# A change to a kernel

A Trainium2 kernel in raw Bass. Each change is traced through the code before it is run; then its result is given, and at the end why.

## The inputs

From the reference program:

~~~python
kernel_name = 'mk_rec_standalone_d1_rec_r8_f6aee1'
~~~

The reference program's inputs, by name, type and shape:

~~~text
r_items: int32 [1024, 50]
r_inputs: int32 [1024, 50]
r_alias_inputs: int32 [1024, 50]
L0_rec_item_features: float32 [12501, 128]
L0_rec_adj_row: int32 [150000]
L0_rec_adj_col: int32 [150000]
L0_rec_adj_val: float32 [150000]
L0_rec_emb: float32 [12501, 128]
L0_rec_w_1: float32 [256, 128]
L0_rec_w_2: float32 [128, 1]
L0_rec_glu1_w: float32 [128, 128]
L0_rec_glu1_b: float32 [128]
L0_rec_glu2_w: float32 [128, 128]
~~~

## The kernel

This version passes the check below. Parts that the changes do not touch are left out, as marked.

~~~python
from contextlib import ExitStack
import numpy as np
import concourse.bass as bass
from concourse import mybir
F32 = mybir.dt.float32
BF16 = mybir.dt.bfloat16
F16 = mybir.dt.float16
I32 = mybir.dt.int32
ALU = mybir.AluOpType
ACT = mybir.ActivationFunctionType
AX = mybir.AxisListType
P = 128
N, D = 12501, 128
E = 150000
EP = 125
EC = E // EP
R = 256
NB = -(-N // R)
NBLK = NB * R // P
FULL, LAST = N // P, N % P
GS = 8
SUB = 10
SC = GS * SUB
CHUNKS = [80, 160, 320, 320, 320]
assert sum(CHUNKS) == EC
W = 4
RING = 4
PW = 5
ROUND = W * RING
PTURN = PW * RING
CAPS = [-(-((EP * c + NB * (P - 1)) // P) // ROUND) * ROUND for c in CHUNKS]
CMAX, CAPMAX = max(CHUNKS), max(CAPS)
TILES = sum(CAPS)
TPAD = TILES + ROUND
TILE0 = [sum(CAPS[:k]) for k in range(len(CAPS) + 1)]
COL0 = [sum(CHUNKS[:k]) for k in range(len(CHUNKS) + 1)]
K = len(CHUNKS)
MID = CAPMAX // 2
LO = 11
COLBITS = 14
QT = -(-CAPMAX // P)
B, L = 1024, 50
ST = B // P
OBW = 512
OB = -(-N // OBW)
OG = 5
SG = 4
SGS = [(l, min(SG, L - l)) for l in range(0, L, SG)]
NG = len(SGS)
GL = 10
PIECES = 7
TR = NBLK // SG
W_K, EPS = 12.0, 1e-12
assert OB == 5 * OG and NBLK % PIECES == 0 and ST % 2 == 0
def sub_units(n):
    return n // SC
def build(nc, x, out):
    ctx = ExitStack()
    with ctx:
        def sb(name, shape, dt):
            return ctx.enter_context(nc.sbuf_tensor(name, shape, dt))
        def sem(name):
            return ctx.enter_context(nc.semaphore(name))
        WORDS = 48640
        arena = sb("arena", [P, WORDS], F32)
        top = [0]
        def view(words, shape, dt, at=None, parts=P):
            start = top[0] if at is None else at
            if at is None:
                top[0] += words
            assert start + words <= WORDS, (start, words)
            v = arena[0:parts, start:start + words]
            if dt is not F32:
                v = v.bitcast(dt)
            names = " ".join("abcd"[:len(shape)])
            sizes = {"abcd"[n]: s for n, s in enumerate(shape)}
            if len(shape) > 1:
                v = v.rearrange(f"p ({names}) -> p {names}", **sizes)
            return v
        ACCW = NBLK * D
        acc = view(ACCW, [ACCW], F32)[:, 0:NBLK * D]
        low = top[0]
        rows = view(EC, [EC], I32)
        cols = view(EC, [EC], I32)
        vals = view(EC, [EC], F32)
        lo, hi, v1, v2, v3, qf, tf, t0, t1, pk = (view(CMAX, [CMAX], F32 if n < 7 else I32) for n in range(10))
        r1 = view(CMAX, [CMAX], F32)
        binb = view(CMAX // 2, [CMAX], BF16)
        vb = view(CMAX // 2, [CMAX], BF16)
        oh = view(CMAX * NB // 2, [CMAX, NB], BF16)
        GMAX = CMAX // GS
        before = view(SC * NB // 2, [SUB, GS, NB], BF16)
        cnt_w = NB * GMAX
        cnt_at = top[0]
        top[0] += cnt_w
        inc_at = top[0]
        top[0] += cnt_w
        picked = view(2 * GS * NB, [2, GS, NB], F32)
        rst_at = top[0]
        oht = view(2 * PW * CAPMAX // 2, [2, PW, CAPMAX], BF16)
        ohq = view(2 * PW * P // 2, [2, PW, P], BF16)
        ohi = view(2 * PW * 2 * P // 2, [2, PW, 2 * P], F16)
        ohv = view(2 * PW * 3 * P // 2, [2, PW, 3 * P], BF16)
        high = top[0]
        idx_s = view(TPAD, [TPAD], I32)
        row_s = view(TPAD, [TPAD], F32)
        val_s = view(TPAD, [TPAD], F32)
        gath = view(RING * W * D, [RING, W, D], F32)
        hot = view(2 * W * R, [2, W, R], F32)
        total = view(ACCW, [ACCW], F32, at=low)
        seq = [view(L * D, [L, D], F32, at=a) for a in (0, low + ACCW)]
        stage = view(2 * OG * OBW, [2, OG * OBW], F32, at=L * D)
        nh_at = low + ACCW + L * D
        nh = view(L * P, [L * P], F32, at=nh_at)
        items_i, alias_i, inputs_i = (view(ST * L, [ST, L], I32, at=nh_at + n * ST * L) for n in range(3))
        wrap = view(ST * L, [ST, L], F32, at=nh_at + 3 * ST * L)
        top[0] = nh_at + L * P
        items_f = view(ST * L, [ST, L], F32)
        alias_f = view(ST * L, [ST, L], F32)
# ... lines 120 to 123 left out
        top[0] = high
# ... lines 125 to 153 left out
        iota_q = sb("iota_q", [P, P], BF16)
# ... lines 155 to 159 left out
        ones_b = sb("ones_b", [P, P], BF16)
        zero_b = sb("zero_b", [P, P], BF16)
        ones_f = sb("ones_f", [P, P], F32)
        def bank(name):
            return ctx.enter_context(nc.psum_tensor(name, [P, 512], F32))
        ps_idx, ps_val = bank("ps_idx"), bank("ps_val")
        ps_rank = [bank("ps_rank0"), bank("ps_rank1")]
        ps_app = [ctx.enter_context(nc.psum_tensor(f"ps_app{n}", [P, W, R], F32)) for n in range(2)]
        s_rows, s_cols, s_vals = sem("rows_in"), sem("cols_in"), sem("vals_in")
        s_const = sem("constants_made")
        s_cz = sem("constants_cleared")
        s_dve = sem("vector_step")
        s_oh = sem("bins_onehot")
        s_ct = sem("group_counts")
        s_ctc = sem("group_counts_copied")
        s_cum = sem("prefix_counts")
        s_binof = sem("bin_of_tile")
        s_row1 = sem("bin_row_turned")
        s_tab = sem("bin_table_stored")
        s_before = sem("before_in_group")
        s_rank = sem("ranks_summed")
        s_pick = sem("ranks_picked")
        s_pd = sem("perm_onehots")
        s_pa = sem("perm_values")
        s_pm = sem("perm_matmuls")
        s_pz = sem("perm_banks_done")
        s_ev = sem("perm_banks_read")
        s_idx = sem("indices_in_ring")
        s_g = [sem(f"gathered{n}") for n in range(RING)]
        s_hot = sem("rows_onehot")
        s_mm = sem("tile_products")
        s_add = sem("halves_added")
# ... lines 192 to 232 left out
        h1 = nc.dram_tensor("h1_rows", [NBLK * P, D], F32, kind="Internal").ap()
        comb = nc.dram_tensor("combined_rows", [NBLK * P, D], F32, kind="Internal").ap()
# ... lines 235 to 238 left out
        ps_score = [ps_app[1][:, 2 * n:2 * n + 2, :].rearrange("p a b -> p (a b)") for n in range(2)]
        def wait(eng, s, value):
            if not isinstance(value, int) or value > 0:
                eng.wait_ge(s, value)
        def session_steps(eng, step):
            step(0, 0, None)
            with eng.Fori(0, (ST - 2) // 2) as i:
                step(2 * i + 1, 1, (i, 0))
                step(2 * i + 2, 0, (i, 1))
            step(ST - 1, 1, ((ST - 2) // 2, 0))
        LASTC = ((ST - 1) // 2, 1)
        def score_block(c, j):
            i, par = c
            n = OB * par + j
            return n % 2, OB * i + n // 2 + 1, j * OBW, min(OBW, N - j * OBW)
        def evacuate_scores(eng, mine, c, j):
# ... lines 255 to 262 left out
            dst = stage[:, m % 2, (j % OG) * OBW:(j % OG) * OBW + w]
            scale = rsc[:, par:par + 1]
            if mine:
                ins = eng.activation(dst, ps_score[b][:, 0:w], ACT.Copy, scale=scale)
            else:
                ins = eng.tensor_scalar(dst, ps_score[b][:, 0:w], scale, None, ALU.mult)
            ins.then_inc(s_scev[b], 1)
        halves = [c // W for c in CAPS]
        units = [c // PW for c in CHUNKS]
        phases = halves + [TILES // W]
        idx_base = [sum(phases[:n]) + RING * n for n in range(K + 2)]
        hot_base = [sum(phases[:n]) + 2 * n for n in range(K + 2)]
        mm_base = [sum(phases[:n]) for n in range(K + 2)]
        unit_base = [sum(units[:n]) for n in range(K + 1)]
        subs = [c // SC for c in CHUNKS]
        sub_base = [sum(subs[:n]) for n in range(K + 1)]
        block = ctx.enter_context(nc.Block())
        def loop(eng, count, body, start=0):
            if count > start:
                with eng.Fori(start, count) as i:
                    body(i)
        def merged(eng, k, apply_turn, perm_turn):
            a = CAPS[k] // ROUND
            p = CHUNKS[k + 1] // PTURN if k + 1 < K else 0
            both = min(a, p)
            def two(i):
                for h in range(RING):
                    apply_turn(k, i, h)
                    perm_turn(k + 1, i, h)
            loop(eng, both, two)
            loop(eng, a, lambda i: [apply_turn(k, i, h) for h in range(RING)], both)
            loop(eng, p, lambda i: [perm_turn(k + 1, i, h) for h in range(RING)], both)
        @block.sync
        def _(sp):
            sp.dma_start(rows[0:EP, :], x["row"].rearrange("(p j) -> p j", p=EP)).then_inc(s_rows, 16)
            sp.dma_start(cols[0:EP, :], x["col"].rearrange("(p j) -> p j", p=EP)).then_inc(s_cols, 16)
            sp.dma_start(vals[0:EP, :], x["val"].rearrange("(p j) -> p j", p=EP)).then_inc(s_vals, 16)
            for t, src in ((w1a, x["w1"][0:P, :]), (w1b, x["w1"][P:2 * P, :]), (g1, x["g1"]), (g2, x["g2"]),
                           (pos, x["emb"][0:L, :]), (w2, x["w2"])):
                sp.dma_start(t[:], src).then_inc(s_w, 16)
            sp.dma_start(gb[:], x["gb"].rearrange("(p a) -> p a", a=1)).then_inc(s_w, 16)
            def load_table(dst, src, s):
                v = dst.rearrange("p (b d) -> p b d", d=D)
                sp.dma_start(v[:, 0:FULL, :], src[0:FULL * P, :].rearrange("(b p) d -> p b d", p=P)).then_inc(s, 16)
                sp.dma_start(v[0:LAST, FULL, :], src[FULL * P:N, :]).then_inc(s, 16)
            sp.wait_ge(s_sorted, 1)
            load_table(total, x["emb"], s_emb)
            for dst, src in ((items_i, "items"), (alias_i, "alias"), (inputs_i, "inputs")):
                sp.dma_start(dst, x[src].rearrange("(t p) l -> p t l", p=P)).then_inc(s_ids, 16)
            sp.wait_ge(s_h1, 1)
            sp.dma_start(h1.rearrange("(b p) d -> p b d", p=P),
                         acc.rearrange("p (b d) -> p b d", d=D)).then_inc(s_h1w, 16)
            sp.wait_ge(s_h1w, 16)
            sp.wait_ge(s_total, 1)
            load_table(acc, x["feat"], s_feat)
            comb_v = comb.rearrange("(b p) d -> p b d", p=P)
            for q in range(PIECES):
                w = NBLK // PIECES
                sp.wait_ge(s_comb, q + 1)
                sp.dma_start(comb_v[:, q * w:q * w + w, :],
                             acc[:, q * w * D:(q + 1) * w * D].rearrange("p (b d) -> p b d", d=D)).then_inc(s_combw, 16)
            sp.sem_inc(s_free, 2)
            def store_scores(c):
                i, par = c
                for q in range(OB // OG):
                    m = OG * par + q
                    j = q * OG + OG - 1
                    n = OB * par + j
                    sp.wait_ge(s_scev[0], OB * i + n // 2 + 1)
                    sp.sem_inc(s_staged, 1)
                    sp.wait_ge(s_scev[1], OB * i + (n + 1) // 2)
                    sp.sem_inc(s_staged, 1)
                    w = min(OG * OBW, N - q * OG * OBW)
                    sp.dma_start(out[bass.ds((2 * i + par) * P, P), q * OG * OBW:q * OG * OBW + w],
                                 stage[:, m % 2, 0:w]).then_inc(s_out[m % 2], 16)
                    sp.wait_ge(s_out[m % 2], 16 * (OG * i + m // 2 + 1))
                    sp.sem_inc(s_free, 1)
            with sp.Fori(0, ST // 2) as i:
                store_scores((i, 0))
                store_scores((i, 1))
        @block.gpsimd
        def _(pool):
            kw = dict(allow_small_or_imprecise_dtypes=True)
            pool.iota(iota_bin[:], [[1, NB]], base=0, channel_multiplier=0, **kw).then_inc(s_const, 1)
            pool.iota(iota_q[:], [[1, P]], base=0, channel_multiplier=0, **kw).then_inc(s_const, 1)
            pool.iota(iota_t[:], [[1, CAPMAX]], base=-MID, channel_multiplier=0, **kw).then_inc(s_const, 1)
            pool.iota(iota_r[:], [[1, R]], base=0, channel_multiplier=0, **kw).then_inc(s_const, 1)
            pool.iota(iota_tq[:], [[P, QT]], base=0, channel_multiplier=1, **kw).then_inc(s_const, 1)
            pool.memset(ones_b[:], 1.0).then_inc(s_cz, 1)
            pool.memset(ones_f[:], 1.0).then_inc(s_cz, 1)
            pool.memset(zero_b[:], 0.0).then_inc(s_cz, 1)
            pool.memset(ident[:], 0.0).then_inc(s_cz, 1)
            pool.wait_ge(s_cz, 4)
            pool.affine_select(out=ident[:], in_=ident[:], compare_op=ALU.not_equal, fill=1.0,
                               base=0, pattern=[[-1, P]], channel_multiplier=1).then_inc(s_const, 1)
            pool.affine_select(out=below[:], in_=ones_b[:], compare_op=ALU.is_ge, fill=0.0,
                               base=-1, pattern=[[1, P]], channel_multiplier=-1).then_inc(s_const, 1)
            for k in range(K + 1):
                table = x["emb"] if k < K else h1
                if k == K:
                    pool.wait_ge(s_h1w, 16)
                def turn(i):
                    for h in range(RING):
                        pool.wait_ge(s_idx, idx_base[k] + i * RING + h + 1)
                        pool.sem_inc(s_cz, 1)
                        for u in range(W):
                            n = h * W + u
                            pool.indirect_dma_start(
                                out=gath[:, h, u, :], out_offset=None, in_=table[:, :],
                                in_offset=bass.IndirectOffsetOnAxis(ap=iring[:, n:n + 1], axis=0),
                            ).then_inc(s_g[h], 16)
                loop(pool, phases[k] // RING, turn)
            pool.wait_ge(s_combw, 16 * PIECES)
            with pool.Fori(0, ST // 2) as i:
                for par in range(2):
                    pool.wait_ge(s_sidx, 2 * i + par + 1)
                    pool.sem_inc(s_cz, 1)
                    for l in range(L):
                        pool.indirect_dma_start(
                            out=seq[par][:, l, :], out_offset=None, in_=comb[:, :],
                            in_offset=bass.IndirectOffsetOnAxis(ap=idx50[:, par, l:l + 1], axis=0),
                        ).then_inc(s_seq[par][l // GL], 16)
        CONSTS = 7
        @block.vector
        def _(dve):
            steps = [0]
            def link(ins):
                steps[0] = steps[0] + 1
                ins.then_inc(s_dve, 1)
                dve.wait_ge(s_dve, steps[0])
            def counted_loop(count, per, body):
                start = steps[0]
                with dve.Fori(0, count) as i:
                    steps[0] = start + i * per
                    body(i)
                steps[0] = start + count * per
            def prep(k):
                c, at = CHUNKS[k], slice(COL0[k], COL0[k + 1])
                e = slice(0, EP)
                if k == 0:
                    dve.wait_ge(s_rows, 16)
                link(dve.tensor_scalar(t0[e, 0:c], rows[e, at], 8, None, ALU.arith_shift_right))
                dve.tensor_copy(binb[e, 0:c], t0[e, 0:c])
                link(dve.tensor_scalar(t1[e, 0:c], rows[e, at], R - 1, None, ALU.bitwise_and))
                if k == 0:
                    dve.wait_ge(s_cols, 16)
                link(dve.scalar_tensor_tensor(out=pk[e, 0:c], in0=t1[e, 0:c], scalar=float(1 << COLBITS),
                                              in1=cols[e, at], op0=ALU.mult, op1=ALU.add))
                link(dve.tensor_scalar(t0[e, 0:c], pk[e, 0:c], (1 << LO) - 1, None, ALU.bitwise_and))
                link(dve.tensor_scalar(t1[e, 0:c], pk[e, 0:c], LO, None, ALU.arith_shift_right))
                dve.tensor_scalar(lo[e, 0:c], t0[e, 0:c], 1.0 / 64, None, ALU.mult)
                dve.tensor_scalar(hi[e, 0:c], t1[e, 0:c], float(1 << LO) / 64, None, ALU.mult)
                if k == 0:
                    dve.wait_ge(s_vals, 16)
                link(dve.tensor_copy(vb[e, 0:c], vals[e, at]))
                dve.tensor_copy(v1[e, 0:c], vb[e, 0:c])
                link(dve.tensor_tensor(r1[e, 0:c], vals[e, at], vb[e, 0:c], ALU.subtract))
                link(dve.tensor_copy(vb[e, 0:c], r1[e, 0:c]))
                dve.tensor_copy(v2[e, 0:c], vb[e, 0:c])
                link(dve.tensor_tensor(v3[e, 0:c], r1[e, 0:c], vb[e, 0:c], ALU.subtract))
            def rank(k):
                c, e = CHUNKS[k], slice(0, EP)
                G = c // GS
                cnt = view(cnt_w, [cnt_w], F32, at=cnt_at)[:, 0:NB * G]
                inc = view(cnt_w, [cnt_w], F32, at=inc_at)[:, 0:NB * G]
                rst = view(cnt_w, [cnt_w], F32, at=rst_at)[:, 0:NB * G]
                cnt3, inc3, rst3 = (v.rearrange("p (b g) -> p b g", g=G) for v in (cnt, inc, rst))
                def onehot(i):
                    at = bass.ds(i * SC, SC)
                    dve.tensor_tensor(oh[e, at, :], binb[e, at].unsqueeze(2).to_broadcast([EP, SC, NB]),
                                      iota_bin[e, :].unsqueeze(1).to_broadcast([EP, SC, NB]),
                                      ALU.is_equal).then_inc(s_oh, 1)
                loop(dve, subs[k], onehot)
                link(dve.memset(rst, 1.0))
                link(dve.memset(rst3[:, :, 0:1], 0.0))
                dve.wait_ge(s_ctc, 1 + sub_base[k + 1])
                link(dve.tensor_tensor_scan(inc, rst, cnt, 0.0, ALU.mult, ALU.add))
                link(dve.tensor_scalar(tiles_i[:].unsqueeze(2), inc3[:, :, G - 1:G], float(P - 1), None, ALU.add))
                link(dve.tensor_scalar(tiles_i[:], tiles_i[:], 7, None, ALU.arith_shift_right))
                link(dve.tensor_copy(tiles_f[:], tiles_i[:]))
                link(dve.tensor_tensor_scan(tiles_inc[:], ones_f[:, 0:NB], tiles_f[:], 0.0, ALU.mult, ALU.add))
                link(dve.tensor_tensor(base[:], tiles_inc[:], tiles_f[:], ALU.subtract))
                link(dve.tensor_scalar(base[:], base[:], float(P), None, ALU.mult))
                link(dve.tensor_tensor(inc, inc, cnt, ALU.subtract))
                dve.tensor_tensor(cnt3, inc3, base[:].unsqueeze(2).to_broadcast([P, NB, G]),
                                  ALU.add).then_inc(s_cum, 1)
                link(dve.tensor_tensor(past[:], iota_tq[:].unsqueeze(2).to_broadcast([P, QT, NB - 1]),
                                       tiles_inc[:, 0:NB - 1].unsqueeze(1).to_broadcast([P, QT, NB - 1]),
                                       ALU.is_ge))
                link(dve.tensor_reduce(bin_of[:], past[:], AX.X, ALU.add))
                dve.tensor_scalar(bin_of[:], bin_of[:], float(R), None, ALU.mult).then_inc(s_binof, 1)
                dve.wait_ge(s_row1, k + 1)
                dve.tensor_copy(tab[0:1, TILE0[k]:TILE0[k + 1]], ps_rank[1][0:1, 0:CAPS[k]]).then_inc(s_tab, 1)
                link(dve.memset(before[e, :, 0, :], 0.0))
                def sub_batch(i):
                    for s in range(1, GS):
                        ins = dve.tensor_tensor(before[e, :, s, :], before[e, :, s - 1, :],
                                                oh[e, bass.ds(i * SC, SC), :].rearrange(
                                                    "p (g s) b -> p g s b", s=GS)[:, :, s - 1, :], ALU.add)
                        if s < GS - 1:
                            link(ins)
                    ins.then_inc(s_before, 1)
                    for g in range(SUB):
                        n = g % 2
                        dve.wait_ge(s_rank, sub_base[k] * SUB + i * SUB + g + 1)
                        ins = dve.tensor_tensor(
                            picked[e, n], ps_rank[n][e, 0:GS * NB].rearrange("p (s b) -> p s b", b=NB),
                            oh[e, bass.ds(i * SC + g * GS, GS), :], ALU.mult)
                        ins.then_inc(s_pick, 1)
                        dve.wait_ge(s_pick, 2 + sub_base[k] * SUB + i * SUB + g + 1)
                        dve.tensor_reduce(r1[e, bass.ds(i * SC + g * GS, GS)], picked[e, n], AX.X, ALU.add)
                counted_loop(subs[k], GS - 2, sub_batch)
                link(dve.memset(picked[0:1, 0, 0, 0:1], 0.0))
                link(dve.tensor_copy(pk[e, 0:c], r1[e, 0:c]))
                link(dve.tensor_scalar(t0[e, 0:c], pk[e, 0:c], 7, None, ALU.arith_shift_right))
                link(dve.tensor_scalar(t1[e, 0:c], pk[e, 0:c], P - 1, None, ALU.bitwise_and))
                dve.tensor_scalar(tf[e, 0:c], t0[e, 0:c], float(-MID), None, ALU.add)
                link(dve.tensor_copy(qf[e, 0:c], t1[e, 0:c]))
            def perm_turn(k, i, h):
                e, n, cap = slice(0, EP), h % 2, CAPS[k]
                dve.wait_ge(s_pm, unit_base[k] + i * RING + h + 1)
                for u in range(PW):
                    at = bass.ds(i * PTURN + h * PW + u, 1)
                    dve.tensor_scalar(ohq[e, n, u, :], iota_q[e, :], qf[e, at], None, ALU.is_equal)
                    dve.tensor_scalar(ohi[e, n, u, 0:P], iota_q[e, :], qf[e, at], lo[e, at],
                                      ALU.is_equal, ALU.mult)
                    dve.tensor_scalar(ohi[e, n, u, P:2 * P], iota_q[e, :], qf[e, at], hi[e, at],
                                      ALU.is_equal, ALU.mult)
                    ins = dve.tensor_scalar(oht[e, n, u, 0:cap], iota_t[e, 0:cap], tf[e, at], None,
                                            ALU.is_equal)
                ins.then_inc(s_pd, 1)
            def evacuate(k):
                cap, at = CAPS[k], slice(TILE0[k], TILE0[k + 1])
                dve.wait_ge(s_pz, k + 1)
                word = arena[:, cnt_at:cnt_at + cap].bitcast(I32)
                part = arena[:, inc_at:inc_at + cap].bitcast(I32)
                link(dve.tensor_scalar(word, ps_idx[:, 0:cap], 64.0, None, ALU.mult))
                link(dve.tensor_scalar(idx_s[:, at], word, (1 << COLBITS) - 1, None, ALU.bitwise_and))
                link(dve.tensor_scalar(part, word, COLBITS, None, ALU.arith_shift_right))
                link(dve.tensor_copy(row_s[:, at], part))
                link(dve.tensor_copy(val_s[:, at], ps_val[:, 0:cap]))
                link(dve.memset(picked[0:1, 0, 0, 0:1], 0.0))
                dve.sem_inc(s_ev, 1)
            def fill(t, h):
                dve.tensor_copy(iring[:, h * W:h * W + W], idx_s[:, bass.ds(t, W)]).then_inc(s_idx, 1)
            def make_hot(t, n, u):
                at = bass.ds(t, 1)
                return dve.tensor_scalar(hot[:, n, u, :], iota_r[:], row_s[:, at], val_s[:, at],
                                         ALU.is_equal, ALU.mult)
            def start_apply(k):
                first = TILE0[k] if k < K else 0
                if k:
                    dve.wait_ge(s_idx, idx_base[k])
                    dve.wait_ge(s_hot, hot_base[k])
                for h in range(RING):
                    fill(first + h * W, h)
                for n in range(2):
                    for u in range(W):
                        ins = make_hot(first + n * W + u, n, u)
                    ins.then_inc(s_hot, 1)
            regs = [[dve.alloc_register(f"bin_{h}_{u}") for u in range(W)] for h in range(RING)]
            def apply_turn(k, i, h):
# ... lines 525 to 529 left out
                offs = [dve.snap(r, min_val=0, max_val=(NB - 1) * R) for r in regs[h]]
                dve.wait_ge(s_mm, mm_base[k] + i * RING + h + 1)
                fill(t + ROUND, h)
                for u in range(W):
                    part = target(k)[:, bass.ds(offs[u], R)]
                    dve.wait_ge(s_acc, 1 + done + i * ROUND + h * W + u)
                    ins = dve.tensor_tensor(part, part, ps_app[n][:, u, :], ALU.add)
                    ins.then_inc(s_acc, 1)
                    last = make_hot(t + 2 * W + u, n, u)
                last.then_inc(s_hot, 1)
                dve.wait_ge(s_acc, 1 + done + i * ROUND + h * W + W)
                dve.sem_inc(s_add, 1)
            def target(k):
                return acc if k < K else total
            link(dve.memset(acc, 0.0))
            link(dve.memset(idx_s, 0))
            link(dve.memset(row_s, 0.0))
            link(dve.memset(val_s, 0.0))
            link(dve.memset(tab[:], 0))
            dve.sem_inc(s_acc, 1)
            dve.sem_inc(s_add, 2)
            dve.sem_inc(s_pick, 2)
            dve.wait_ge(s_const, CONSTS)
            prep(0)
            rank(0)
            loop(dve, CHUNKS[0] // PTURN, lambda i: [perm_turn(0, i, h) for h in range(RING)])
            evacuate(0)
            for k in range(K):
                start_apply(k)
                if k + 1 < K:
                    prep(k + 1)
                    rank(k + 1)
                else:
                    link(dve.memset(total[:, FULL * D:NBLK * D], 0.0))
                    dve.sem_inc(s_sorted, 1)
                merged(dve, k, apply_turn, perm_turn)
                if k + 1 < K:
                    evacuate(k + 1)
            dve.sem_inc(s_h1, 1)
            dve.wait_ge(s_emb, 32)
            dve.tensor_tensor(total, total, acc, ALU.add).then_inc(s_total, 1)
            dve.wait_ge(s_ids, 48)
            link(dve.tensor_copy(items_f, items_i))
            link(dve.tensor_scalar(wrap, items_f, 0.0, float(N), ALU.is_lt, ALU.mult))
            link(dve.tensor_tensor(items_f, items_f, wrap, ALU.add))
            link(dve.tensor_scalar(items_f, items_f, 0.0, float(N - 1), ALU.max, ALU.min))
            link(dve.tensor_copy(alias_f, alias_i))
# ... lines 577 to 583 left out
            def select(i):
                dve.wait_ge(s_sel, ST * i + 1)
                for t in range(ST):
                    dve.scalar_tensor_tensor(out=scrap[:, t, :], in0=iota_r[:, 0:L], scalar=alias_f[:, t, bass.ds(i, 1)],
                                             in1=items_f[:, t, :], op0=ALU.is_equal, op1=ALU.mult,
                                             accum_out=idx_f[:, t, bass.ds(i, 1)]).then_inc(s_sel, 1)
            loop(dve, L, lambda i: [select(i), [apply_turn(K, i, h) for h in range(RING)]])
            loop(dve, phases[K] // RING, lambda i: [apply_turn(K, i, h) for h in range(RING)], L)
            dve.wait_ge(s_sel, 1 + ST * L)
            dve.wait_ge(s_feat, 32)
            w = NBLK // PIECES * D
            for q in range(PIECES):
                at = slice(q * w, q * w + w)
                dve.scalar_tensor_tensor(out=acc[:, at], in0=total[:, at], scalar=1.0 / 3, in1=acc[:, at],
                                         op0=ALU.mult, op1=ALU.add).then_inc(s_comb, 1)
            def fill_session(t, par):
                dve.tensor_copy(idx50[:, par, :], idx_f[:, t, :] if isinstance(t, int) else
                                idx_f[:, bass.ds(t, 1), :].rearrange("p a l -> p (a l)")).then_inc(s_sidx, 1)
            fill_session(0, 0)
            dve.wait_ge(s_combw, 16 * PIECES)
# ... lines 604 to 608 left out
            total3 = total.rearrange("p (b d) -> p b d", d=D)
            def scale_rows(first, count, n, r):
                wait(dve, s_turned, r - 1)
                dve.tensor_tensor(turn_in[:, n, 0:count, :], total3[:, bass.ds(first, count), :],
                                  row_n[:, bass.ds(first, count)].unsqueeze(2).to_broadcast([P, count, D]),
                                  ALU.mult).then_inc(s_scaled, 1)
            scale_rows(0, SG, 0, 0)
            scale_rows(SG, SG, 1, 1)
            def scale_two(i):
                for n in range(2):
                    scale_rows(i * 2 * SG + n * SG, SG, n, 2 * i + n)
            loop(dve, TR // 2, scale_two, 1)
            scale_rows(TR * SG, NBLK - TR * SG, 0, TR)
            def session(t, par, c):
                for g, (l0, wl) in enumerate(SGS):
                    n = (par * NG + g) % 2
                    dve.wait_ge(s_tr, t * NG + g + 1)
                    wait(dve, s_m1, t * NG + g - 1)
                    dve.tensor_copy(seq_t[:, n, 0:wl * P], ps_turn[n][:, 0:wl * P]).then_inc(s_seqt, 1)
                    for l in range(l0, l0 + wl):
# ... lines 629 to 635 left out
                    if c:
                        for j in (2 * g, 2 * g + 1):
                            if j < OB:
                                evacuate_scores(dve, 0, c, j)
                wait(dve, s_ht, t)
                dve.tensor_scalar(hs_n, hs, cinv[:, bass.ds(t, 1)], None, ALU.mult).then_inc(s_hsn, 1)
                dve.wait_ge(s_bt, t * NG + NG)
                link(dve.tensor_tensor(beta, ps_beta, mask[:, bass.ds(t, 1), :].rearrange("p a l -> p (a l)"), ALU.mult))
# ... lines 644 to 659 left out
                dve.sem_inc(s_rsc, 1)
            per = 2 * L + 1 + 3
            first = steps[0]
            def step(t, par, c):
                steps[0] = first + t * per
                session(t, par, c)
            session_steps(dve, step)
            steps[0] = first + ST * per
            for j in range(OB):
                evacuate_scores(dve, 0, LASTC, j)
        @block.tensor
        def _(pe):
            pe.wait_ge(s_const, CONSTS)
            pe.sem_inc(s_pm, 2)
            pe.wait_ge(s_w, 16 * 7)
            pe.transpose(ps_app[0][:, 0, 0:P], g1[:], ident[:])
            pe.transpose(ps_app[0][:, 0, P:2 * P], g2[:], ident[:])
            pe.transpose(ps_app[0][:, 1, 0:L], pos[:], ident[0:L, 0:L]).then_inc(s_wt, 1)
            pe.wait_ge(s_wtc, 3)
            pe.matmul(ps_app[0][:, 1, L:2 * L], w1a[:], pos_t[:], start=True, stop=True).then_inc(s_wt, 1)
            pe.wait_ge(s_wtc, 4)
            def rank(k):
                c = CHUNKS[k]
                G = c // GS
                cnt3 = view(cnt_w, [cnt_w], F32, at=cnt_at)[:, 0:NB * G].rearrange("p (b g) -> p b g", g=G)
                pe.wait_ge(s_pick, 2 + sub_base[k] * SUB)
                def counts(i):
                    pe.wait_ge(s_oh, sub_base[k] + i + 1)
                    pe.wait_ge(s_ctc, 1 + sub_base[k] + i)
                    o = oh[0:EP, bass.ds(i * SC, SC), :].rearrange("p (g s) b -> p g s b", s=GS)
                    for s in range(GS):
                        ins = pe.matmul(ps_rank[0][:, 0:SUB * NB], ones_b[0:EP, :], o[:, :, s, :],
                                        start=(s == 0), stop=(s == GS - 1))
                    ins.then_inc(s_ct, 1)
                loop(pe, subs[k], counts)
                pe.wait_ge(s_binof, k + 1)
                for q in range(-(-CAPS[k] // P)):
                    w = min(P, CAPS[k] - q * P)
                    ins = pe.matmul(ps_rank[1][0:1, q * P:q * P + w], bin_of[:, q:q + 1], ident[:, 0:w],
                                    start=True, stop=True)
                ins.then_inc(s_row1, 1)
                pe.wait_ge(s_cum, k + 1)
                pe.wait_ge(s_tab, k + 1)
                def sub_batch(i):
                    pe.wait_ge(s_before, sub_base[k] + i + 1)
                    for g in range(SUB):
                        n = g % 2
                        pe.wait_ge(s_pick, sub_base[k] * SUB + i * SUB + g + 1)
                        dst = ps_rank[n][0:EP, 0:GS * NB]
                        pe.matmul(dst, below[0:EP, 0:EP], oh[0:EP, bass.ds(i * SC + g * GS, GS), :],
                                  start=True, stop=False)
                        pe.matmul(dst, ones_b[0:EP, 0:EP], before[0:EP, g, :, :], start=False, stop=False)
                        cum = cnt3[0:1, :, bass.ds(i * SUB + g, 1)].rearrange("p b g -> p g b")
                        pe.matmul(dst, ones_f[0:1, 0:EP], cum.to_broadcast([1, GS, NB]),
                                  start=False, stop=True).then_inc(s_rank, 1)
                loop(pe, subs[k], sub_batch)
            def open_banks(k):
                if k:
                    pe.wait_ge(s_ev, k)
                for b in (ps_idx, ps_val):
                    pe.matmul(b[:, 0:CAPS[k]], zero_b[:, :], iota_t[:, 0:CAPS[k]], start=True, stop=False,
                              skip_group_check=True)
            def perm_turn(k, i, h):
                n, cap = h % 2, CAPS[k]
                pe.wait_ge(s_pa, unit_base[k] + i * RING + h + 1)
                for u in range(PW):
                    o = oht[0:EP, n, u, 0:cap]
                    for m in range(2):
                        pe.matmul(ps_idx[:, 0:cap], ohi[0:EP, n, u, m * P:m * P + P], o,
                                  start=False, stop=False, skip_group_check=True)
                    for m in range(3):
                        ins = pe.matmul(ps_val[:, 0:cap], ohv[0:EP, n, u, m * P:m * P + P], o,
                                        start=False, stop=False, skip_group_check=True)
                ins.then_inc(s_pm, 1)
            def close_banks(k):
                for b in (ps_idx, ps_val):
                    ins = pe.matmul(b[:, 0:CAPS[k]], zero_b[:, :], iota_t[:, 0:CAPS[k]], start=False, stop=True,
                                    skip_group_check=True)
                ins.then_inc(s_pz, 1)
            def apply_turn(k, i, h):
                n = h % 2
                used = mm_base[k] // RING * 64
                pe.wait_ge(s_hot, hot_base[k] + i * RING + h + 1)
                pe.wait_ge(s_g[h], used + i * 64 + 64)
                pe.wait_ge(s_add, mm_base[k] + i * RING + h + 1)
                for u in range(W):
                    for r in range(R // P):
                        ins = pe.matmul(ps_app[n][:, u, r * P:r * P + P], hot[:, n, u, r * P:r * P + P],
                                        gath[:, h, u, :], start=True, stop=True)
                ins.then_inc(s_mm, 1)
# ... lines 750 to 760 left out
            loop(pe, phases[K] // RING, lambda i: [apply_turn(K, i, h) for h in range(RING)])
            def turn_rows(count, n, r):
                pe.wait_ge(s_scaled, r + 1)
                wait(pe, s_norm, r - 1)
                for b in range(count):
                    ins = pe.transpose(ps_turn[n][:, b * P:b * P + P], turn_in[:, n, b, :], ident[:])
                ins.then_inc(s_turned, 1)
# ... lines 768 to 772 left out
            def scores(c, j):
                i, par = c
                b, n, at, w = score_block(c, j)
                if j == 0:
                    pe.wait_ge(s_sstc, 2 * i + par + 1)
                wait(pe, s_scev[b], n - 1)
                pe.matmul(ps_score[b][:, 0:w], sess_t[:, par, :], total[:, at:at + w],
                          start=True, stop=True).then_inc(s_sc[b], 1)
            def session(t, par, c):
                half = t // 2 if isinstance(t, int) else c[0] + (1 - par)
                def hidden(g):
                    l0, wl = SGS[g]
                    pe.wait_ge(s_seqt, t * NG + g + 1)
                    wait(pe, s_psm, t * 2 * NG + g - 1)
                    pe.matmul(ps_hid[g % 2][:, 0:wl * P], w1b[:], seq_t[:, (par * NG + g) % 2, 0:wl * P],
                              start=True, stop=True).then_inc(s_m1, 1)
                for g, (l0, wl) in enumerate(SGS):
                    n = (par * NG + g) % 2
                    wait(pe, s_seqt, t * NG + g - 1)
                    for l in range(l0, l0 + wl):
                        if l % GL == 0:
# ... lines 794 to 806 left out
                def gates(g):
                    l0, wl = SGS[g]
                    pe.wait_ge(s_psm, t * 2 * NG + NG + g + 1)
                    n = (par * NG + g) % 2
                    for l in range(l0, l0 + wl):
                        ins = pe.matmul(ps_beta[:, l:l + 1], gate[:, n, (l - l0) * P:(l - l0 + 1) * P], w2[:],
                                        start=True, stop=True)
                    ins.then_inc(s_bt, 1)
                for g, (l0, wl) in enumerate(SGS):
                    use = NG + g
                    pe.wait_ge(s_psm, t * 2 * NG + max(g + 1, use - 1))
                    dst = ps_hid[use % 2][:, 0:wl * P]
                    pe.matmul(dst, g1_t[:], nh[:, l0 * P:(l0 + wl) * P], start=True, stop=False)
# ... lines 820 to 830 left out
        def _(act):
            act.sem_inc(s_ctc, 1)
            def counts(k):
                G = CHUNKS[k] // GS
                cnt3 = view(cnt_w, [cnt_w], F32, at=cnt_at)[:, 0:NB * G].rearrange("p (b g) -> p b g", g=G)
                def copy(i):
                    act.wait_ge(s_ct, sub_base[k] + i + 1)
                    act.activation(cnt3[:, :, bass.ds(i * SUB, SUB)],
                                   ps_rank[0][:, 0:SUB * NB].rearrange("p (g b) -> p b g", b=NB),
                                   ACT.Copy).then_inc(s_ctc, 1)
                loop(act, subs[k], copy)
            def perm_turn(k, i, h):
                n, e = h % 2, slice(0, EP)
                act.wait_ge(s_pd, unit_base[k] + i * RING + h + 1)
                for u in range(PW):
                    at = bass.ds(i * PTURN + h * PW + u, 1)
                    for m, v in enumerate((v1, v2, v3)):
                        ins = act.activation(ohv[e, n, u, m * P:m * P + P], ohq[e, n, u, :], ACT.Copy,
                                             scale=v[e, at])
                ins.then_inc(s_pa, 1)
            act.wait_ge(s_wt, 1)
            act.activation(g1_t[:], ps_app[0][:, 0, 0:P], ACT.Copy).then_inc(s_wtc, 1)
            act.activation(g2_t[:], ps_app[0][:, 0, P:2 * P], ACT.Copy).then_inc(s_wtc, 1)
            act.activation(pos_t[:], ps_app[0][:, 1, 0:L], ACT.Copy).then_inc(s_wtc, 1)
            act.wait_ge(s_wt, 2)
            act.activation(pos_w[:], ps_app[0][:, 1, L:2 * L], ACT.Copy).then_inc(s_wtc, 1)
            for k in range(K):
                counts(k)
                loop(act, CHUNKS[k] // PTURN, lambda i: [perm_turn(k, i, h) for h in range(RING)])
            act.wait_ge(s_comb, PIECES)
            total3 = total.rearrange("p (b d) -> p b d", d=D)
            act.sem_inc(s_rss, 1)
            def squares(i):
                act.wait_ge(s_rss, i + 1)
                act.activation(square, total3[:, bass.ds(i, 1), :].rearrange("p a d -> p (a d)"), ACT.Square,
                               accum_out=row_ss[:, bass.ds(i, 1)]).then_inc(s_rss, 1)
            loop(act, NBLK, squares)
            act.wait_ge(s_rss, NBLK + 1)
            act.activation(row_n[:], row_ss[:], ACT.Sqrt).then_inc(s_rroot, 1)
            def place(first, count, n, r):
                act.wait_ge(s_turned, r + 1)
                act.activation(total[:, bass.ds(first * P, count * P)], ps_turn[n][:, 0:count * P],
                               ACT.Copy).then_inc(s_norm, 1)
            loop(act, TR // 2, lambda i: [place(i * 2 * SG + n * SG, SG, n, 2 * i + n) for n in range(2)])
            place(TR * SG, NBLK - TR * SG, 0, TR)
            def session(t, par, c):
# ... lines 877 to 886 left out
                act.wait_ge(s_ht, t + 1)
                act.activation(hs_t, ps_mean, ACT.Copy).then_inc(s_htc, 1)
                for g, (l0, wl) in enumerate(SGS):
                    act.wait_ge(s_z, t * NG + g + 1)
                    wait(act, s_bt, t * NG + g - 1)
                    act.activation(gate[:, (par * NG + g) % 2, 0:wl * P], ps_hid[(NG + g) % 2][:, 0:wl * P],
                                   ACT.Sigmoid, bias=gb[:]).then_inc(s_psm, 1)
                act.wait_ge(s_sst, t + 1)
                act.activation(sess_t[:, par, :], ps_sess, ACT.Copy).then_inc(s_sstc, 1)
                act.wait_ge(s_ss, t + 1)
                act.activation(root[:, par:par + 1], ss[:, par:par + 1], ACT.Sqrt).then_inc(s_root, 1)
# ... lines 898 to 900 left out
_INS = {"items": "r_items", "inputs": "r_inputs", "alias": "r_alias_inputs", "feat": "L0_rec_item_features",
        "row": "L0_rec_adj_row", "col": "L0_rec_adj_col", "val": "L0_rec_adj_val", "emb": "L0_rec_emb",
        "w1": "L0_rec_w_1", "w2": "L0_rec_w_2", "g1": "L0_rec_glu1_w", "gb": "L0_rec_glu1_b", "g2": "L0_rec_glu2_w"}
def kernel(**inputs):
# ... lines 905 to 908 left out
    for name, full in _INS.items():
        a = np.ascontiguousarray(inputs[full])
        arrays[f"in_{name}"] = a
        x[name] = nc.dram_tensor(f"in_{name}", a.shape, mybir.dt.from_np(a.dtype), kind="ExternalInput").ap()
    out = nc.dram_tensor("scores", (B, N), F32, kind="ExternalOutput").ap()
# ... lines 914 to 917 left out
~~~

## The check

Each version is built for the chip and then run in the instruction-level simulator with its race detector on. The run must end, and the outputs must be finite and agree with the reference within bounds. A version can fail by a data race, a semaphore race, a deadlock, NaN or inf, wrong values, a read of memory that it has not written, or a refusal by the build. The simulator fills memory that was never written with NaN and refuses most reads of bytes that still belong to an earlier tile.

## Change 1, to the kernel above

~~~diff
--- before.py
+++ after.py
@@ -52,8 +52,6 @@
 TR = NBLK // SG
 W_K, EPS = 12.0, 1e-12
 assert OB == 5 * OG and NBLK % PIECES == 0 and ST % 2 == 0
-def sub_units(n):
-    return n // SC
 def build(nc, x, out):
     ctx = ExitStack()
     with ctx:
@@ -83,13 +81,13 @@
         rows = view(EC, [EC], I32)
         cols = view(EC, [EC], I32)
         vals = view(EC, [EC], F32)
-        lo, hi, v1, v2, v3, qf, tf, t0, t1, pk = (view(CMAX, [CMAX], F32 if n < 7 else I32) for n in range(10))
+        CPAD = CMAX + PW
+        lo, hi, v1, v2, v3, qf, tf, t0, t1, pk = (view(CPAD, [CPAD], F32 if n < 7 else I32) for n in range(10))
         r1 = view(CMAX, [CMAX], F32)
         binb = view(CMAX // 2, [CMAX], BF16)
         vb = view(CMAX // 2, [CMAX], BF16)
         oh = view(CMAX * NB // 2, [CMAX, NB], BF16)
         GMAX = CMAX // GS
-        before = view(SC * NB // 2, [SUB, GS, NB], BF16)
         cnt_w = NB * GMAX
         cnt_at = top[0]
         top[0] += cnt_w
@@ -101,7 +99,7 @@
         ohq = view(2 * PW * P // 2, [2, PW, P], BF16)
         ohi = view(2 * PW * 2 * P // 2, [2, PW, 2 * P], F16)
         ohv = view(2 * PW * 3 * P // 2, [2, PW, 3 * P], BF16)
-        high = top[0]
+        high = top[0] = max(top[0], low + ACCW + 2 * L * P + (5 * ST + 1) * L)
         idx_s = view(TPAD, [TPAD], I32)
         row_s = view(TPAD, [TPAD], F32)
         val_s = view(TPAD, [TPAD], F32)
@@ -176,7 +174,6 @@
         s_binof = sem("bin_of_tile")
         s_row1 = sem("bin_row_turned")
         s_tab = sem("bin_table_stored")
-        s_before = sem("before_in_group")
         s_rank = sem("ranks_summed")
         s_pick = sem("ranks_picked")
         s_pd = sem("perm_onehots")
@@ -274,6 +271,7 @@
         hot_base = [sum(phases[:n]) + 2 * n for n in range(K + 2)]
         mm_base = [sum(phases[:n]) for n in range(K + 2)]
         unit_base = [sum(units[:n]) for n in range(K + 1)]
+        made_base = [b + n for n, b in enumerate(unit_base)]
         subs = [c // SC for c in CHUNKS]
         sub_base = [sum(subs[:n]) for n in range(K + 1)]
         block = ctx.enter_context(nc.Block())
@@ -390,12 +388,6 @@
                 steps[0] = steps[0] + 1
                 ins.then_inc(s_dve, 1)
                 dve.wait_ge(s_dve, steps[0])
-            def counted_loop(count, per, body):
-                start = steps[0]
-                with dve.Fori(0, count) as i:
-                    steps[0] = start + i * per
-                    body(i)
-                steps[0] = start + count * per
             def prep(k):
                 c, at = CHUNKS[k], slice(COL0[k], COL0[k + 1])
                 e = slice(0, EP)
@@ -453,15 +445,7 @@
                 dve.tensor_scalar(bin_of[:], bin_of[:], float(R), None, ALU.mult).then_inc(s_binof, 1)
                 dve.wait_ge(s_row1, k + 1)
                 dve.tensor_copy(tab[0:1, TILE0[k]:TILE0[k + 1]], ps_rank[1][0:1, 0:CAPS[k]]).then_inc(s_tab, 1)
-                link(dve.memset(before[e, :, 0, :], 0.0))
                 def sub_batch(i):
-                    for s in range(1, GS):
-                        ins = dve.tensor_tensor(before[e, :, s, :], before[e, :, s - 1, :],
-                                                oh[e, bass.ds(i * SC, SC), :].rearrange(
-                                                    "p (g s) b -> p g s b", s=GS)[:, :, s - 1, :], ALU.add)
-                        if s < GS - 1:
-                            link(ins)
-                    ins.then_inc(s_before, 1)
                     for g in range(SUB):
                         n = g % 2
                         dve.wait_ge(s_rank, sub_base[k] * SUB + i * SUB + g + 1)
@@ -471,26 +455,29 @@
                         ins.then_inc(s_pick, 1)
                         dve.wait_ge(s_pick, 2 + sub_base[k] * SUB + i * SUB + g + 1)
                         dve.tensor_reduce(r1[e, bass.ds(i * SC + g * GS, GS)], picked[e, n], AX.X, ALU.add)
-                counted_loop(subs[k], GS - 2, sub_batch)
+                loop(dve, subs[k], sub_batch)
                 link(dve.memset(picked[0:1, 0, 0, 0:1], 0.0))
                 link(dve.tensor_copy(pk[e, 0:c], r1[e, 0:c]))
                 link(dve.tensor_scalar(t0[e, 0:c], pk[e, 0:c], 7, None, ALU.arith_shift_right))
                 link(dve.tensor_scalar(t1[e, 0:c], pk[e, 0:c], P - 1, None, ALU.bitwise_and))
                 dve.tensor_scalar(tf[e, 0:c], t0[e, 0:c], float(-MID), None, ALU.add)
                 link(dve.tensor_copy(qf[e, 0:c], t1[e, 0:c]))
-            def perm_turn(k, i, h):
-                e, n, cap = slice(0, EP), h % 2, CAPS[k]
-                dve.wait_ge(s_pm, unit_base[k] + i * RING + h + 1)
+            def make_unit(at0, n, cap):
+                e = slice(0, EP)
                 for u in range(PW):
-                    at = bass.ds(i * PTURN + h * PW + u, 1)
+                    at = bass.ds(at0 + u, 1)
                     dve.tensor_scalar(ohq[e, n, u, :], iota_q[e, :], qf[e, at], None, ALU.is_equal)
                     dve.tensor_scalar(ohi[e, n, u, 0:P], iota_q[e, :], qf[e, at], lo[e, at],
-                                      ALU.is_equal, ALU.mult)
-                    dve.tensor_scalar(ohi[e, n, u, P:2 * P], iota_q[e, :], qf[e, at], hi[e, at],
                                       ALU.is_equal, ALU.mult)
                     ins = dve.tensor_scalar(oht[e, n, u, 0:cap], iota_t[e, 0:cap], tf[e, at], None,
                                             ALU.is_equal)
                 ins.then_inc(s_pd, 1)
+            def start_perm(k):
+                wait(dve, s_pd, made_base[k])
+                make_unit(0, 0, CAPS[k])
+            def perm_turn(k, i, h):
+                dve.wait_ge(s_pm, unit_base[k] + i * RING + h + 1)
+                make_unit(i * PTURN + (h + 1) * PW, 1 - h % 2, CAPS[k])
             def evacuate(k):
                 cap, at = CAPS[k], slice(TILE0[k], TILE0[k + 1])
                 dve.wait_ge(s_pz, k + 1)
@@ -541,6 +528,8 @@
                 dve.sem_inc(s_add, 1)
             def target(k):
                 return acc if k < K else total
+            for v in (lo, qf, tf):
+                link(dve.memset(v[0:EP, CMAX:CPAD], 0.0))
             link(dve.memset(acc, 0.0))
             link(dve.memset(idx_s, 0))
             link(dve.memset(row_s, 0.0))
@@ -552,6 +541,7 @@
             dve.wait_ge(s_const, CONSTS)
             prep(0)
             rank(0)
+            start_perm(0)
             loop(dve, CHUNKS[0] // PTURN, lambda i: [perm_turn(0, i, h) for h in range(RING)])
             evacuate(0)
             for k in range(K):
@@ -559,6 +549,7 @@
                 if k + 1 < K:
                     prep(k + 1)
                     rank(k + 1)
+                    start_perm(k + 1)
                 else:
                     link(dve.memset(total[:, FULL * D:NBLK * D], 0.0))
                     dve.sem_inc(s_sorted, 1)
@@ -670,7 +661,7 @@
         @block.tensor
         def _(pe):
             pe.wait_ge(s_const, CONSTS)
-            pe.sem_inc(s_pm, 2)
+            pe.sem_inc(s_pm, 1)
             pe.wait_ge(s_w, 16 * 7)
             pe.transpose(ps_app[0][:, 0, 0:P], g1[:], ident[:])
             pe.transpose(ps_app[0][:, 0, P:2 * P], g2[:], ident[:])
@@ -701,14 +692,16 @@
                 pe.wait_ge(s_cum, k + 1)
                 pe.wait_ge(s_tab, k + 1)
                 def sub_batch(i):
-                    pe.wait_ge(s_before, sub_base[k] + i + 1)
                     for g in range(SUB):
                         n = g % 2
                         pe.wait_ge(s_pick, sub_base[k] * SUB + i * SUB + g + 1)
                         dst = ps_rank[n][0:EP, 0:GS * NB]
                         pe.matmul(dst, below[0:EP, 0:EP], oh[0:EP, bass.ds(i * SC + g * GS, GS), :],
                                   start=True, stop=False)
-                        pe.matmul(dst, ones_b[0:EP, 0:EP], before[0:EP, g, :, :], start=False, stop=False)
+                        for s in range(GS - 1):
+                            col = oh[0:EP, bass.ds(i * SC + g * GS + s, 1), :]
+                            pe.matmul(ps_rank[n][0:EP, (s + 1) * NB:GS * NB], ones_b[0:EP, 0:EP],
+                                      col.to_broadcast([EP, GS - 1 - s, NB]), start=False, stop=False)
                         cum = cnt3[0:1, :, bass.ds(i * SUB + g, 1)].rearrange("p b g -> p g b")
                         pe.matmul(dst, ones_f[0:1, 0:EP], cum.to_broadcast([1, GS, NB]),
                                   start=False, stop=True).then_inc(s_rank, 1)
@@ -841,9 +834,10 @@
                 loop(act, subs[k], copy)
             def perm_turn(k, i, h):
                 n, e = h % 2, slice(0, EP)
-                act.wait_ge(s_pd, unit_base[k] + i * RING + h + 1)
+                act.wait_ge(s_pd, made_base[k] + i * RING + h + 1)
                 for u in range(PW):
                     at = bass.ds(i * PTURN + h * PW + u, 1)
+                    act.activation(ohi[e, n, u, P:2 * P], ohq[e, n, u, :], ACT.Copy, scale=hi[e, at])
                     for m, v in enumerate((v1, v2, v3)):
                         ins = act.activation(ohv[e, n, u, m * P:m * P + P], ohq[e, n, u, :], ACT.Copy,
                                              scale=v[e, at])
~~~

### Trace

1. The diff, hunk by hunk.
   - `sub_units` goes; no printed line uses it.
   - `CPAD = CMAX + PW` = 325 widens ten buffers, `lo` to `pk`. `before` goes.
   - `high` becomes a maximum with the session region's end.
   - `s_before` goes. `made_base` is added.
   - `counted_loop` goes, and `sub_batch` runs under `loop`.
   - Vector `perm_turn` becomes `make_unit`, `start_perm` and `perm_turn`, which makes one unit ahead. The `hi` half of `ohi` leaves the vector engine.
   - Columns CMAX:CPAD of `lo`, `qf` and `tf` are cleared. `start_perm` is called after each `rank`.
   - `s_pm` starts at 1 instead of 2.
   - PE replaces the `before` matmul with seven suffix matmuls.
   - ACT waits on `made_base` and writes the `hi` half of `ohi`.

2. Space. NB = 49, NBLK = 98, ACCW = 12544. CAPS are 128, 208, 368, 368, 368, so TILES = 1440 and TPAD = 1456.
   In words, `low` is 12544, and rows, cols and vals bring it to 16144. Ten buffers of 325 give 19394, `r1` 19714, `binb` and `vb` 20034, and `oh` 27874. The two count regions give 31794 and `picked` 32578, which is `rst_at`. Then `oht` gives 34418, `ohq` 35058, `ohi` 36338 and `ohv` 38258.
   The maximum's other arm is 12544 + 12544 + 12800 + 41*50 = 39938. Adding 3*1456, 2048 and 2048 gives 48402, against 48640 words. It fits by 238 words, or 952 bytes per partition, if the left-out lines allocate no arena words above `high`.

3. Removal of `before`. The PE wait on `s_before` and the vector increment go together. `counted_loop` existed for the links inside `sub_batch`; none remain there, so plain `loop` leaves `steps` consistent. No printed use of `before` is left.

4. Rank sums. Position s of a group of 8 needs the column counts of positions below s. For s = 0 the matmul writes `(s + 1) * NB:GS * NB` = 49:392 with `oh` row 0 broadcast to 7 slots; for s = 6 it writes 343:392 with one slot. Position 3 therefore receives rows 0, 1 and 2, as `before` did.
   The first matmul has `start=True` over 0:392, so every later column's bit is set. The Trainium skill's PSUM page says a matmul without `first_mm` adds where the bit is set, so the sums accumulate. All parts fit one 2 KiB bank, and 0/1 bf16 operands are exact. `oh` reaches PE after `s_cum`, which follows the `s_ct` chain that consumed `s_oh`, so the rows are written.

5. Does one-ahead with `s_pm` at 1 keep two slots safe? Units per chunk are 16, 32, 64, 64, 64, all even. At global unit g the vector engine waits `unit_base[k] + i * RING + h + 1` = g + 1, which means units 0 to g-1 are multiplied. It then makes unit g+1 in slot `1 - h % 2`, the slot of unit g-1.
   First trip: g = 0 waits 1, met by PE's initial increment, and unit 1 goes into slot 1. Middle: g = 8 waits 9, unit 7 is done, and slot 1 is refilled with unit 9. Last of chunk 0: g = 15 waits 16, unit 14 is done, and slot 0 is refilled. The PE wait on `s_pa` orders ACT's reads of the slot before those matmuls. No overwrite occurs here.

6. Counts of `s_pd`. Chunk 0 makes one unit in `start_perm` and 16 in turns, 17 in all. `made_base` is 0, 17, 50, 115, 180, 245, matching. `start_perm(1)` waits 17, which covers the surplus unit in slot 0 before that slot is rewritten. ACT's first wait in chunk 1 is 17 + 0 + 0 + 1 = 18, the new unit and not the surplus one. The surplus is never consumed by ACT or PE.

7. ACT's new write of `ohi[e, n, u, P:2 * P]`. Unit j's `s_pd` follows a vector wait that finished PE's unit j-2, so the previous reader of the slot is done. PE's read is after `s_pa`, incremented by the last activation of the turn. `scale=hi[e, at]` is a [P,1] pointer; `hi` is written by `prep` before `make_unit`. The product is a 0/1 value times `hi`, the same value as before.

8. `rst` at 32578 spans 1960 words, so it overlaps `oht` (1840 words) and 120 words of `ohq`. `rank(k + 1)` writes `rst` after `evacuate(k)` waited `s_pz`, so PE has finished. The surplus writes precede linked vector instructions in `evacuate`. The first new unit is made only after `rank`'s last linked step, so `rst` is finished with.

9. Which columns does the surplus unit read? For the last turn `at0 = i * PTURN + (h + 1) * PW`. In a 320-column chunk, i = 15 and h = 3 give 300 + 20 = 320, so it reads 320..324, which the new memset cleared. In chunk 0, `loop(dve, CHUNKS[0] // PTURN, ...)` has 4 trips, and i = 3, h = 3 give 60 + 20 = 80, so it reads `qf`, `lo` and `tf` at 80..84.
   Who wrote those? `prep(0)` writes `lo[e, 0:c]` with c = 80, and `rank(0)` writes `tf[e, 0:c]` and `qf[e, 0:c]`. The memset covers 320:325 only. Is there an alias? The buffers lie at 16144 and up; `memset(acc)` ends at 12544, and `total`, which overlaps, is first written after the last chunk is prepared. No printed line writes columns 80..84 before this read.

10. Consequence. Those words hold the simulator's NaN fill. `ohq` becomes `is_equal` against NaN, which is 0. The following instruction, `ALU.is_equal, ALU.mult` with `lo[e, at]`, gives 0 * NaN = NaN into `ohi` slot 0. Chunk 1 repeats this at columns 160..164, which are also beyond its 160 written columns. The bad unit is overwritten by `start_perm` and never multiplied, so final scores would not carry it; the failure depends on the check stopping at a NaN on the way or at the unwritten read.

11. Weighing. Slots, semaphore counts, space and the rank sums hold on the printed lines. The one certain fault is the unwritten read by the last turn of chunk 0, on every schedule, producing NaN in `ohi`. The forecast is a stop there, most likely reported as NaN on the way and next most likely as an unwritten read. A pass remains possible only if nothing inspects that discarded unit.

Verdict before the run: it produces NaN or inf (chance of passing: 23 in 100).

### Result

The version read memory that it had not written, or went out of bounds.

~~~text
RuntimeError: Attempt to read data for sbuf tensor arena (id: 6) accessed memory that's uninitialized
~~~

## Trying a fix

Step 9 found this fault: the uninitialized read of `arena` fits columns 80 to 84 of `qf`, `lo` and `tf`. Columns 160 to 164 would follow in chunk 1. The clear must begin at CHUNKS[0], not CMAX, covering every chunk's surplus.

~~~diff
--- before.py
+++ after.py
@@ -530,5 +530,5 @@
                 return acc if k < K else total
             for v in (lo, qf, tf):
-                link(dve.memset(v[0:EP, CMAX:CPAD], 0.0))
+                link(dve.memset(v[0:EP, CHUNKS[0]:CPAD], 0.0))
             link(dve.memset(acc, 0.0))
             link(dve.memset(idx_s, 0))
~~~

The clear now covers columns 80 to 324, so the surplus units of chunks 0, 1 and 2 to 4 read written words. It is linked before `prep(0)`, and later chunks overwrite what they use. No semaphore count or space total changes. The remaining risk is a fault that the early stop hid, in the suffix matmuls, the ACT write of `ohi` or the left-out session views; the trace found none, so a pass is likely. Chance of passing: 86 in 100.

The patched version passed the check.

The run confirms that clearing from `CHUNKS[0]` ends the refused read and that the rest of the change passes with it; the patched version was not run on a chip. It cures the unwritten read and gives up nothing of the change. The surplus unit is still made and discarded, now from zeros. Ending the last turn of each chunk without a `make_unit` call was another place to mend, and was not tried.

## Why change 1 failed

The rule that decides the case is the check's own: the vector engine may not read an unwritten word, even for a result that is thrown away. The likely refused instruction is the `ohq` line of `make_unit`, which reads `qf[e, at]` before the other two buffers are reached.

Before the change the same one-hot lines used `i * PTURN + h * PW + u`, at most 79 in chunk 0, so every column they read had been written by `prep(0)` and `rank(0)`.

By the code a chip's scores would not be harmed: ACT and PE never consume that unit, and where another chunk follows, `start_perm` rewrites slot 0 first. The patch therefore makes the discarded read a defined one and leaves the scores as they were.

The trace in hindsight. Step 9 decided the case. The verdict ranked the report wrongly.

Step 11 is false in "most likely reported as NaN on the way and next most likely as an unwritten read": the simulator refused the read itself. Step 10's chain to "NaN into `ohi` slot 0" was likely not reached, since the `ohq` line reads `qf` before the next line reads `lo`; its "Chunk 1 repeats this" would come later still.

The sums recount: 48402 of 48640 words, and `made_base` 0, 17, 50, 115, 180, 245. Step 2 rested on left-out lines for further arena allocations; the build got as far as running, which settles that the space fits. Step 11's open doubt, whether anything inspects the discarded unit, is settled: its reads are inspected. The patched version's pass agrees with steps 4 to 8 on the rank sums, slots and counts.

To carry over. When a loop is changed to prepare one step ahead, work out the index of the surplus last step for every chunk size, and check that those columns were written, not only the ones past the largest chunk.
